# A change to a kernel

A Trainium2 kernel in raw Bass. Each change is traced through the code before it is run; then its result is given, and at the end why.

## The inputs

From the reference program:

~~~python
kernel_name = 'mk_adaln_attn_ffn_d1_seqx_r8_5ad9c4'
~~~

The reference program's inputs, by name, type and shape:

~~~text
x: float32 [128, 32, 256]
cond_2048: float32 [128, 256]
L0_cond_rms_weight: float32 [256]
L0_cond_Wk: float32 [256, 256]
L0_cond_Wo: float32 [256, 256]
L0_cond_ln_gamma: float32 [256]
L0_cond_ln_beta: float32 [256]
L0_attn_W_attn: float32 [256, 768]
L0_attn_b_attn: float32 [768]
L0_attn_W_proj: float32 [256, 256]
L0_attn_b_proj: float32 [256]
L0_cond2_W_ih: float32 [256, 768]
L0_cond2_W_hh: float32 [256, 768]
L0_cond2_b_ih: float32 [768]
L0_cond2_b_hh: float32 [768]
L0_ffn_weight: float32 [256, 256]
L0_ffn_scale_weight: float32 [256]
L0_ffn_bias: float32 [256]
~~~

## The kernel

This version passes the check below. Parts that the changes do not touch are left out, as marked.

~~~python
from contextlib import ExitStack
import numpy as np
import concourse.bass as bass
from concourse import mybir
ALU = mybir.AluOpType
ACT = mybir.ActivationFunctionType
AX_X = mybir.AxisListType.X
F32 = mybir.dt.float32
I32 = mybir.dt.int32
F32R = mybir.dt.float32r
B, S, E = 128, 32, 256
NH, HD = 32, 8
NBLK = 8
P = 128
C = E // P
TB = P // S
GT = 4
GB = GT * TB
NG = B // GB
# ... lines 20 to 25 left out
GC = GT * P
GH = 2
TH = GT // GH
HT = TH * S
VW = NQ * HD
MASKED = -10000.0
# ... lines 32 to 40 stand in the diff
FILL_OFFSET = {("r", 0): 0, ("z", 0): 0, ("r", 1): 1, ("z", 1): 1, ("n", 0): 2, ("n", 1): 3}
V_GAMMA, V_BETA, V_BPROJ, V_FFNB, V_BIH, V_BHH, V_BQ, V_BK, V_BV = 0, 2, 4, 6, 8, 14, 20, 22, 24
NVEC = 26
R_Q, R_RMS, R_FSC = range(3)
NROW = 3
def shape_constants():
# ... lines 47 to 52 left out
    member = np.zeros((P, MH), np.float32)
    share = np.zeros((P, GC), np.float32)
    for b in range(GB):
# ... lines 56 to 61 stand in the diff
K_ID, K_FILL, K_KEEP, K_KEY, K_MEMBER = 0, P, P + S, P + 2 * S, P + 2 * S + 1
K_SHARE = K_MEMBER + MH
K_HEAD_KEY = K_SHARE + GC
NCONST = K_HEAD_KEY + HG
def adaln_attn_gru_ffn(nc, x_tok, x_feat, cond_t, wkwo, wqkv, wp, wih, whh, wf, vecs, rows, consts, v_dram, out):
    ctx = ExitStack()
    with ctx:
        def sb(name, shape, dt=F32):
            return ctx.enter_context(nc.sbuf_tensor(name, shape, dt))
        def sem(name):
            return ctx.enter_context(nc.semaphore(name))
        xf = sb("xf", [P, C, NG, S, GB])
        yT_r = [sb(f"yT_r{k}", [P, C, GC], F32R) for k in range(2)]
# ... lines 75 to 80 left out
        blkT_even = sb("blkT_even", [P, C, GB, NBLK])
        blk_pair = sb("blk_pair", [P, C, NBLK, 2, GB])
        ssq = sb("ssq", [P, NG])
        dotq = sb("dotq", [P, NG])
        rinv = sb("rinv", [P, NG])
# ... lines 86 to 92 stand in the diff
        proj_r = sb("proj_r", [P, E], F32R)
        st = sb("st", [P, GT, 6])
        mv = sb("mv", [P, GT, 2])
        rstd = sb("rstd", [P, GT])
        centre = sb("centre", [P, GT])
        minus_half = sb("minus_half", [P, GT])
        minus_one = sb("minus_one", [P, GT])
# ... lines 100 to 107 left out
        vec = sb("vec", [P, NVEC])
# ... lines 109 to 111 left out
        b_qkv = sb("b_qkv", [P, 3 * C])
        b_out = sb("b_out", [P, C])
        kst = sb("kst", [P, NCONST])
        hT = sb("hT", [P, 2, C, B])
        w_qkv_r = [sb(f"w_qkv_r{k}", [P, C, 3 * E], F32R) for k in range(2)]
        with ExitStack() as first_group_only:
            w_qkv = first_group_only.enter_context(nc.sbuf_tensor("w_qkv", [P, C, 3 * E], F32))
# ... lines 119 to 122 left out
        with ExitStack() as attention_only:
# ... lines 124 to 128 left out
            sc = attention_only.enter_context(nc.sbuf_tensor("sc", [P, 2, NH * S], F32))
# ... lines 130 to 142 left out
        Q_COLS, K_COLS, V_COLS = (slice(m * E, (m + 1) * E) for m in range(3))
# ... lines 144 to 146 left out
        member = kst[:, K_MEMBER:K_MEMBER + MH]
        share = kst[:, K_SHARE:K_SHARE + GC]
        head_key = kst[:, K_HEAD_KEY:K_HEAD_KEY + HG]
        ps_s = ctx.enter_context(nc.psum_tensor("ps_s", [P, 1024], F32))
        ps_t = ctx.enter_context(nc.psum_tensor("ps_t", [P, 1024], F32))
        ps_o = ctx.enter_context(nc.psum_tensor("ps_o", [P, 512], F32))
        ps_m = ctx.enter_context(nc.psum_tensor("ps_m", [P, 512], F32))
        ps_a = ctx.enter_context(nc.psum_tensor("ps_a", [P, 1024], F32))
# ... lines 155 to 159 left out
        l_wp = sem("l_wp")
# ... lines 161 to 169 left out
        kw_out = sem("kw_out")
        kw_red = sem("kw_red")
        c_mean = sem("c_mean")
        c_pow = sem("c_pow")
        c_dot = sem("c_dot")
        c_row = sem("c_row")
# ... lines 176 to 187 stand in the diff
        proj_hi = sem("proj_hi")
        proj_lo = sem("proj_lo")
        r_mm = sem("r_mm")
# ... lines 191 to 196 stand in the diff
        centre_done = sem("centre_done")
        y_done = sem("y_done")
        yt_mm = sem("yt_mm")
        yt_hi = sem("yt_hi")
        yt_lo = sem("yt_lo")
# ... lines 202 to 204 left out
        beta_mm = sem("beta_mm")
        b_qkv_done = sem("b_qkv_done")
        bv_mm = sem("bv_mm")
        b_out_done = sem("b_out_done")
        q_mm = sem("q_mm")
        k_mm = sem("k_mm")
# ... lines 211 to 250 left out
        f_mm = sem("f_mm")
        f_out = sem("f_out")
        stored = [[sem(f"stored{q}_{m}") for m in range(C)] for q in range(2)]
# ... lines 254 to 267 stand in the diff
            return kw_ahead[:, k + 1, :] if k else kw_first[:, 1, :]
        def keys_and_outs(k):
            return kw_ahead[:, k % 2:k + 2:k + 1 - k % 2, :] if k else kw_first[:, :, :]
        def x_group(g):
            return x_tok[bass.ds(g * GT, GT), :, :].rearrange("t p e -> p t e")
        def gate_bank(which, m):
            return {"r": ps_s, "z": ps_t, "n": ps_a}[which][:, m * 512:(m + 1) * 512]
# ... lines 275 to 289 left out
        def _(sp):
# ... lines 291 to 308 left out
            def load_k(k, half):
                cols = slice(half * TH * P, (half + 1) * TH * P)
# ... lines 311 to 357 left out
            def store_last(half):
                f = QUADS - 1
                cols = slice(2 * half * B, (2 * half + 2) * B)
                sp.wait_ge(f_out, 4 * C * f + 4 * half + 4)
                sp.dma_start(out[f, :, :, cols], ost[:, f % 2, :, cols]).then_inc(stored[f % 2][half], DMA)
# ... lines 363 to 371 left out
        def _(pool):
            nc.gpsimd.memset(oT[:, :, :], 0.0).then_inc(warm_zeros, 1)
# ... lines 374 to 379 stand in the diff
            def inverse_std(k):
                pool.wait_ge(bn_done, 2 * k + 4)
                pool.wait_ge(y_done, GT * k)
                nc.gpsimd.tensor_tensor(rstd[:, :], mv[:, :, 1], eps_t[:, :], ALU.add).then_inc(eps_added, 1)
                nc.gpsimd.tensor_tensor(centre[:, :], mv[:, :, 0], minus_one[:, :], ALU.mult).then_inc(mean_neg, 1)
# ... lines 385 to 388 left out
                nc.gpsimd.tensor_tensor(centre[:, :], centre[:, :], rstd[:, :], ALU.mult).then_inc(centre_done, 1)
            def inverse_std_half(h):
                tiles = slice(h * TH, (h + 1) * TH)
# ... lines 392 to 394 left out
            def inverse_rms(j):
                cols = slice(CHAINS[j][0], CHAINS[j][-1] + 1)
                pool.wait_ge(c_mean, j + 1)
                nc.gpsimd.tensor_tensor(rinv[:, cols], rinv[:, cols], minus_half[:, 0:len(CHAINS[j])],
                                        ALU.pow).then_inc(c_pow, 1)
            def block_sums(k):
                pool.wait_ge(l_xf[k], DMA)
                if k > 1:
                    pool.wait_ge(kw_mm, k - 1)
                for c in range(C):
                    if k > 1:
                        pool.wait_ge(blk_sum, C * (k - 1) + c + 1)
                    four = xf[:, c, k, :, :].rearrange("p (n a w) b -> p n a w b", a=2, w=2)
                    nc.gpsimd.tensor_tensor(blk_pair[:, c, :, :, :], four[:, :, :, 0, :], four[:, :, :, 1, :],
                                            ALU.add).then_inc(blk_half, 1)
                for c in range(C):
                    pool.wait_ge(blk_half, C * (k - 1) + c + 1)
                    nc.gpsimd.tensor_tensor(blkT(k)[:, c, :, :].rearrange("p b n -> p n b"), blk_pair[:, c, :, 0, :],
                                            blk_pair[:, c, :, 1, :], ALU.add).then_inc(blk_sum, 1)
            def fill_ones():
# ... lines 415 to 417 left out
                nc.gpsimd.tensor_copy(ones[:, :, 0:HG], head_key.unsqueeze(1).to_broadcast([P, GT * TB * NQ, HG])
                                      ).then_inc(zeroed, 1)
# ... lines 420 to 431 stand in the diff
            def softmax_shift(n):
                _, kept, shifted, m = halves(n % 2)[1]
                pool.wait_ge(sc_max, 2 * n + 2)
                nc.gpsimd.tensor_tensor(shifted, kept, m.unsqueeze(2).to_broadcast([P, NH // 2, S]),
                                        ALU.subtract).then_inc(sc_sub[1], 1)
            def rest_of_gru_weights(i):
# ... lines 438 to 440 left out
                nc.gpsimd.tensor_tensor(w_r[1], w, w_r[0], ALU.subtract).then_inc(w_lo, 1)
            softmax_shift(0)
# ... lines 443 to 450 stand in the diff
                        block_sums(g + EARLY)
                    if i == 2 and g + 2 < NG:
                        inverse_std(g + 2)
                    if g == NG - 2 and i > 0:
                        rest_of_gru_weights(i - 1)
        @block.scalar
        def _(act):
            def copy_out(dst, src):
                return nc.scalar.activation(dst, src, ACT.Copy)
            def cond_out(k):
                act.wait_ge(kw_mm, k + 1)
                if k > 2:
                    act.wait_ge(kw_red, 2 * k - 2)
                copy_out(keys_and_outs(k), product_bank(k).rearrange("p (a e) -> p a e", a=2)).then_inc(kw_out, 1)
            def round_proj(k, bank, first=False):
                act.wait_ge(proj_mm, k + 1)
                if first:
# ... lines 468 to 474 stand in the diff
                nc.scalar.activation(cT[rows_j, :], cT[rows_j, :], ACT.Exp).then_inc(c_exp, 1)
            def normalise_tokens(k, tiles=range(GT)):
                act.wait_ge(std_done, k + 2 if k else tiles[0] // TH + 1)
                act.wait_ge(centre_done, k + 2 if k else tiles[0] // TH + 1)
                for i in tiles:
                    nc.scalar.activation(y[:, i, :], y[:, i, :], ACT.Identity, bias=centre[:, i:i + 1],
                                         scale=rstd[:, i:i + 1]).then_inc(y_done, 1)
            def round_y(k, c):
                act.wait_ge(yt_mm, C * k + c + 1)
                copy_out(yT_r[0][:, c, :], ps_a[:, c * 512:(c + 1) * 512]).then_inc(yt_hi, 1)
            def q_chunk(k, m):
                act.wait_ge(q_mm, C * k + m + 1)
                if m == 0 and k >= 2:
                    act.wait_ge(sc_mm, 2 * GT * (k - 1))
                nc.scalar.activation(qn[:, k % 2, m, :], ps_a[:, m * GC:(m + 1) * GC], ACT.Identity,
                                     bias=bq[:, m:m + 1], scale=SCALE).then_inc(q_out, 1)
# ... lines 491 to 504 left out
            def softmax_exp(n, p):
                for h in range(2):
                    act.wait_ge(sc_sub[h], n + 1)
                    part = sc[:, p, h * 512:(h + 1) * 512]
# ... lines 509 to 515 left out
            def attn_out(n):
                act.wait_ge(ot_mm, n + 1)
                copy_out(oT[:, :, :].rearrange("p c n -> p (c n)"), ps_m[:, 0:E]).then_inc(ot_out, 1)
            def round_weights(cols):
                for c in range(C):
                    nc.scalar.activation(w_qkv_r[0][:, c, cols], w_qkv[:, c, cols], ACT.Identity,
                                         scale=vec[:, V_GAMMA + c:V_GAMMA + c + 1]).then_inc(wqkv_hi, 1)
            act.wait_ge(warm_zeros, 1)
            copy_out(vbd[:, :, :, :, :].rearrange("p f h b n -> p (f h b) n"),
                     oT[:, 0, :].unsqueeze(1).to_broadcast([P, (HG + 1) * GH * TB, TH * VW])).then_inc(vbd_zero, 1)
            cond_out(0)
            act.wait_ge(l_small, 3 * DMA)
            copy_out(share_r[:, :], share).then_inc(share_ready, 1)
            copy_out(masked[:, :].rearrange("p (h k) -> p h k", k=S),
                     kst[:, K_FILL:K_FILL + S].unsqueeze(1).to_broadcast([P, NH, S])).then_inc(filled, 1)
            cond_exp(0)
            round_proj(0, proj_ps, first=True)
            act.wait_ge(l_qkv, DMA)
# ... lines 534 to 551 stand in the diff
            q_chunk(0, 1)
# ... lines 553 to 559 stand in the diff
                last_group = g + 1 == NG
# ... lines 561 to 573 stand in the diff
                    q_chunk(g + 1, 0)
                    q_chunk(g + 1, 1)
                if i == 1 and g + 2 < NG:
# ... lines 577 to 580 left out
                if i == 3 and g + 2 < NG:
# ... lines 582 to 600 left out
            def sigmoid(t, gate):
                dst, mm, done, b0 = {"r": (rg, g_r, s_r, 0), "z": (zg, g_z, s_z, 2)}[gate]
# ... lines 603 to 634 left out
        def _(dve):
            dve.wait_ge(l_xf[0], DMA)
            for c in range(C):
                nc.vector.tensor_reduce(blkT(0)[:, c, :, :].rearrange("p b n -> p n b"),
                                        xf[:, c, 0, :, :].rearrange("p (n w) b -> p n b w", w=S // NBLK),
                                        axis=AX_X, op=ALU.add).then_inc(blk_sum, 1)
            dve.wait_ge(l_small, 3 * DMA)
            nc.vector.tensor_tensor(wqr[:, :], row[:, R_Q, :], row[:, R_RMS, :], ALU.mult).then_inc(wq_done, 1)
            def cond_sums(k):
                keys, col = block_keys(k), slice(k, k + 1)
                dve.wait_ge(kw_out, k + 1)
                nc.vector.tensor_tensor_reduce(out=junk[:, 0, :], in0=keys, in1=keys, scale=1.0, scalar=0.0,
                                               op0=ALU.mult, op1=ALU.add, accum_out=ssq[:, col]).then_inc(kw_red, 1)
                nc.vector.tensor_tensor_reduce(out=junk[:, 1, :], in0=keys, in1=wqr[:, :], scale=1.0, scalar=0.0,
                                               op0=ALU.mult, op1=ALU.add, accum_out=dotq[:, col]).then_inc(kw_red, 1)
            def cond_mean(j):
                cols = slice(CHAINS[j][0], CHAINS[j][-1] + 1)
                dve.wait_ge(kw_red, 2 * CHAINS[j][-1] + 2)
                nc.vector.tensor_scalar(rinv[:, cols], ssq[:, cols], 1.0 / E, EPS, ALU.mult, ALU.add).then_inc(c_mean, 1)
# ... lines 654 to 696 stand in the diff
                    dve.wait_ge(yt_mm, C * k)
                dve.wait_ge(r_mm, 2 * k + h + 1)
                nc.vector.tensor_tensor(y[:, 2 * h:2 * h + 2, :].rearrange("p t e -> p (t e)"),
                                        xg[:, 2 * h:2 * h + 2, :].rearrange("p t e -> p (t e)"),
                                        banks[:, h * 512:(h + 1) * 512], ALU.add).then_inc(z_done, 1)
            def add_proj(k, banks):
# ... lines 703 to 713 stand in the diff
                    last = nc.vector.bn_aggr(mv[:, i, :], st[:, i, :])
                last.then_inc(bn_done, 1)
                part = slice(h * TH, (h + 1) * TH)
                dve.wait_ge(bn_done, 2 * h + 2)
                nc.vector.tensor_scalar(rstd[:, part], mv[:, part, 1], EPS, None, ALU.add).then_inc(eps_added, 1)
            def centre_half(h):
                part = slice(h * TH, (h + 1) * TH)
                dve.wait_ge(std_done, h + 1)
                nc.vector.scalar_tensor_tensor(centre[:, part], mv[:, part, 0], -1.0, rstd[:, part],
                                               ALU.mult, ALU.mult).then_inc(centre_done, 1)
# ... lines 724 to 734 left out
            def rest_of_weights(done, cols):
                for c in range(C):
                    dve.wait_ge(wqkv_hi, C * (done - 1) + c + 1)
                    nc.vector.scalar_tensor_tensor(
                        w_qkv_r[1][:, c, cols], w_qkv[:, c, cols], vec[:, V_GAMMA + c:V_GAMMA + c + 1],
                        w_qkv_r[0][:, c, cols], ALU.mult, ALU.subtract).then_inc(wqkv_lo, 1)
            def rest_of_y(k):
                for c in range(C):
# ... lines 743 to 753 stand in the diff
                    if not first:
                        dve.wait_ge(sc_sub[h], n)
                    dve.wait_ge(sc_mm, 2 * n + h + 1)
                    nc.vector.memset(carrier[:, h:h + 1], 0.0)
                    nc.vector.copy_predicated(kept, keep.unsqueeze(1).to_broadcast([P, NH // 2, S]),
                                              ps_s[:, h * 512:(h + 1) * 512].rearrange("p (h k) -> p h k", k=S)
                                              ).then_inc(sc_out, 1)
            def softmax_max(n, p):
                for h, kept, _, m in halves(p):
                    dve.wait_ge(sc_out, 2 * n + h + 1)
                    nc.vector.tensor_reduce(m, kept, axis=AX_X, op=ALU.max).then_inc(sc_max, 1)
            def softmax_shift(n, p):
                _, kept, shifted, m = halves(p)[0]
# ... lines 767 to 769 left out
            def normalise(n):
# ... lines 771 to 775 left out
                nc.vector.tensor_tensor(
                    on[:, :].rearrange("p (s q d) -> p q s d", q=NQ, s=HG), o5[:, :, 0:HG, :],
                    rden[:, :].rearrange("p (q s) -> p q s", s=HG).unsqueeze(3).to_broadcast([P, NQ, HG, HD]),
                    ALU.mult).then_inc(o_norm, 1)
            def residual(n, g, i):
                dve.wait_ge(x1_mm, n + 1)
                for c in range(C):
                    xs = xf[:, c, bass.ds(g, 1), :, i * TB:(i + 1) * TB].rearrange("p o t b -> p (o b) t")
                    nc.vector.scalar_tensor_tensor(
                        xs, ps_m[:, E + c * P:E + (c + 1) * P].rearrange("p (b t) -> p b t", b=TB),
                        b_out[:, c:c + 1], xs, ALU.add, ALU.add).then_inc(x1_out, 1)
            dve.wait_ge(wq_done, 1)
            cond_sums(0)
# ... lines 789 to 830 stand in the diff
                                        ALU.mult).then_inc(w_ready, 1)
                nc.vector.tensor_tensor(brz[:, :], vec[:, V_BIH:V_BIH + 4], vec[:, V_BHH:V_BHH + 4],
                                        ALU.add).then_inc(w_ready, 1)
            def tile_step(g, i):
                n = GT * g + i
# ... lines 836 to 857 stand in the diff
                    token_stats(g + 2)
# ... lines 859 to 866 stand in the diff
                    residual(n - 1, (n - 1) // GT, (n - 1) % GT)
# ... lines 868 to 873 stand in the diff
                    tile_step(g, i)
            normalise(NT - 1)
            residual(NT - 1, NG - 1, GT - 1)
            def state(t):
# ... lines 878 to 881 left out
                for c in range(C):
                    dve.wait_ge(s_r, C * t + c + 1)
                    nc.vector.scalar_tensor_tensor(rg[:, c, :], ps_o[:, c * B:(c + 1) * B],
                                                   vec[:, V_BHH + 4 + c:V_BHH + 5 + c], rg[:, c, :],
                                                   ALU.add, ALU.mult).then_inc(rh_done, 1)
# ... lines 887 to 902 left out
            def rest_of_state(t):
                f, part = t // 4, slice(t % 4 * B, (t % 4 + 1) * B)
# ... lines 905 to 907 left out
            def rest_of_input(u):
                for c in range(C):
                    dve.wait_ge(x_hi, C * u + c + 1)
                    lo, hi = (x_pair(x, c, u).rearrange("p (t g b) -> p t g b", t=2, g=NG)
# ... lines 912 to 950 left out
        def _(pe):
            def block_product(k, c):
                bank = product_bank(k)
# ... lines 954 to 958 left out
            def block_products(k):
                for c in range(C):
                    block_product(k, c)
            def cond_row(j):
                pe.wait_ge(c_dot, j + 1)
                nc.tensor.matmul(ps_o[0:len(CHAINS[j]), 320:320 + P], cs[:, CHAINS[j][0]:CHAINS[j][-1] + 1], ident,
# ... lines 965 to 976 stand in the diff
                for i in range(GT):
                    last = nc.tensor.matmul(banks[:, i * E:(i + 1) * E], share_r[:, i * P:(i + 1) * P],
                                            proj_r[:, :], start=True, stop=True)
                    if i % 2:
                        last.then_inc(r_mm, 1)
            def transpose_y(k):
                pe.wait_ge(z_done, 2 * k + 2)
                if 2 <= k < NG - EARLY + 2:
                    pe.wait_ge(kw_out, k + EARLY - 1)
                for c in range(C):
                    for i in range(GT):
                        pe.wait_ge(y_done, GT * k + i + 1)
# ... lines 989 to 1015 stand in the diff
                    if b == 1:
                        pe.wait_ge(yt_lo, C * k + C)
                    for c in range(C):
                        last = nc.tensor.matmul(bank, w_qkv_r[a][:, c, first_col + m * P:first_col + (m + 1) * P],
                                                yT_r[b][:, c, :], start=(a == b == c == 0), stop=(b == 1 and c == C - 1))
                last.then_inc(done, 1)
            def project_v(k, h):
                for i in (2 * h, 2 * h + 1):
                    for c in range(C):
                        for a, b in ((0, 0), (1, 0), (0, 1)):
                            last = nc.tensor.matmul(ps_a[:, i * E:(i + 1) * E], yT_r[a][:, c, i * P:(i + 1) * P],
# ... lines 1027 to 1042 stand in the diff
                                                b_qkv[:, 2 * C + c:2 * C + c + 1], start=(c == 0), stop=(c == C - 1))
                last.then_inc(bv_mm, 1)
            def work_ahead(k, i, h):
                if i == 0:
                    pe.wait_ge(yt_hi, C * k + C)
                    pe.wait_ge(yt_lo, C * k + h + 1)
                    project_qk(k, E, k_mm, h)
# ... lines 1050 to 1057 left out
            def scores(n, g, i, first=False):
# ... lines 1059 to 1062 left out
                for c in range(C):
                    for r in range(RH):
                        rows = slice(r * P // RH, (r + 1) * P // RH)
                        for b in range(TB):
                            cols = slice(i * P + b * S, i * P + (b + 1) * S)
# ... lines 1068 to 1098 left out
            def project_out(n):
                pe.wait_ge(ot_out, n + 1)
                for m in range(C):
                    for c in range(C):
                        last = nc.tensor.matmul(ps_m[:, E + m * P:E + (m + 1) * P], w_p[:, c, m * P:(m + 1) * P],
                                                oT[:, c, :], start=(c == 0), stop=(c == C - 1))
                last.then_inc(x1_mm, 1)
            def keep_warm(products):
                for _ in range(products):
                    nc.tensor.matmul(warm_ps, oT[:, 0, :], oT[:, :, :].rearrange("p c n -> p (c n)"),
                                     start=True, stop=True)
            pe.wait_ge(warm_zeros, 1)
# ... lines 1111 to 1152 stand in the diff
                    done = {"r": g_r, None: g_n, "z": g_z}[which]
                    col = {"r": 0, "z": E, None: 2 * E}[which]
                    for c in range(C):
                        for m in range(C):
                            dst = gate_part(which, m, t) if which else ps_o[:, m * B:(m + 1) * B]
                            last = nc.tensor.matmul(dst, w_hh[:, c, col + m * P:col + (m + 1) * P], old[:, c, :],
# ... lines 1159 to 1163 left out
            def tile_step(g, i):
                n = GT * g + i
                last_group, norm_ahead = g + 1 == NG, g + 2 < NG
                if i == 0 and not last_group:
                    transpose_y(g + 1)
# ... lines 1169 to 1187 stand in the diff
                if g + EARLY < NG and i == 3:
                    pe.wait_ge(v_out, 2 * g + 4)
                    block_products(g + EARLY)
# ... lines 1191 to 1198 stand in the diff
                    pe.wait_ge(sc_out, 2 * NT)
                    from_state(0, ("r",), first=True)
            for g in range(NG):
                for i in range(GT):
# ... lines 1203 to 1205 left out
            def exact_product(dst, w_r, col, rhs_r, first=True):
# ... lines 1207 to 1239 left out
            def ffn_last(half, bank):
                f = QUADS - 1
                cols = slice(2 * half * B, (2 * half + 2) * B)
# ... lines 1243 to 1335 left out
~~~

## The check

Each version is built for the chip and then run in the instruction-level simulator with its race detector on. The run must end, and the outputs must be finite and agree with the reference within bounds. A version can fail by a data race, a semaphore race, a deadlock, NaN or inf, wrong values, a read of memory that it has not written, or a refusal by the build. The simulator fills memory that was never written with NaN and refuses most reads of bytes that still belong to an earlier tile. The race detector takes semaphore waits and drains, with what follows from them, as order. Queue order serves between TensorE's matmuls and transposes, except in the row-tile case below; on another engine it does not order a compute instruction's write after an earlier compute instruction's read, whatever the distance. It also counts as data races, when nothing orders them, two engines on one PSUM bank and 32-partition quadrant, reads included; two matmuls from different row tiles of one tiling mode into one bank and quadrant; and two Pool instructions in which different Q7 cores both read or both write the same 16 partitions, the cores being counted from each operand's start partition. A wait on an engine's compute instruction covers its earlier compute instructions. Most reads of SBUF or PSUM bytes last written under another tensor's name are refused, padding included.

## Change 1, to the kernel above

~~~diff
--- before.py
+++ after.py
@@ -32,9 +32,11 @@
 EPS = 1e-6
 SCALE = float(np.float32(1.0) / np.sqrt(np.float32(HD)))
 QUADS = S // 4
-CHAINS = ((0,), (1,), (2, 3, 4), (5, 6, 7))
+CHAINS = ((0,), (1,), (2,), (3, 4, 5), (6, 7))
+CHAIN_AT = {0: 2, 1: 3, 4: 4}
+SUMS_AT = {(0, 0): 3, (0, 1): 4, (1, 0): 5, (2, 0): 6, (3, 0): 7}
 CW = max(len(c) for c in CHAINS)
-EARLY = 6
+EARLY = 5
 DMA = 16
 LO_ROW = 32
 MH = LO_ROW + GB
@@ -56,6 +58,7 @@
         for row in (b, LO_ROW + b):
             member[b * NBLK:(b + 1) * NBLK, row] = 1.0
             share[row, b * S:(b + 1) * S] = 1.0
+    member[:, GB:LO_ROW] = 1.0
     head_key = np.where(np.arange(P)[:, None] // S == np.arange(HG), key, 0.0)
     return np.ascontiguousarray(np.concatenate([np.eye(P), fill, keep, key, member, share, head_key], 1
                                                ).astype(np.float32))
@@ -86,7 +89,8 @@
         cs = sb("cs", [P, NG])
         cT = sb("cT", [CW, P])
         cmx = sb("cmx", [CW, GB])
-        csum = sb("csum", [CW, GB])
+        share_inv = sb("share_inv", [P, 1])
+        one = sb("one", [P, 1])
         wcol = sb("wcol", [P, NG])
         ra = sb("ra", [P, MH])
         share_r = sb("share_r", [P, GC], F32R)
@@ -176,12 +180,11 @@
         c_max = sem("c_max")
         c_sub = sem("c_sub")
         c_exp = sem("c_exp")
-        c_sum = sem("c_sum")
-        c_inv = sem("c_inv")
-        c_wt = sem("c_wt")
         c_col = sem("c_col")
         weights_kept = sem("weights_kept")
         ra_ready = sem("ra_ready")
+        share_mm = sem("share_mm")
+        share_done = sem("share_done")
         share_ready = sem("share_ready")
         proj_zero = sem("proj_zero")
         proj_mm = sem("proj_mm")
@@ -191,6 +194,7 @@
         z_done = sem("z_done")
         bn_done = sem("bn_done")
         pool_consts = sem("pool_consts")
+        one_ready = sem("one_ready")
         eps_added = sem("eps_added")
         std_done = sem("std_done")
         mean_neg = sem("mean_neg")
@@ -254,14 +258,14 @@
         block = ctx.enter_context(nc.Block())
         proj_ps = ps_a[0:MH, 0:E]
         proj_ps_1 = ps_s[0:MH, 0:E]
-        shift_ps = ps_s[:, 0:3 * C]
-        bias_ps = ps_s[:, 3 * C:4 * C]
+        shift_ps = (ps_s[:, 512:512 + C], ps_s[:, 0:C], ps_o[:, 460:460 + C])
+        bias_ps = ps_o[:, 464:464 + C]
+        share_ps = ps_o[0:MH, 470:471]
         warm_ps = ps_s[:, 512:768]
         def blkT(k):
             return (blkT_even, blkT_odd)[k % 2]
         def product_bank(k):
-            return {0: ps_a[:, 0:512], 1: ps_m[:, :], 2: ps_t[:, 0:512], 3: ps_t[:, 512:1024],
-                    4: ps_s[:, 512:1024], 5: ps_m[:, :]}.get(k, ps_a[:, 0:512])
+            return {1: ps_m[:, :], 2: ps_t[:, 0:512], 3: ps_m[:, :], 4: ps_m[:, :]}.get(k, ps_a[:, 0:512])
         def block_keys(k):
             return kw_ahead[:, k % 2, :] if k else kw_first[:, 0, :]
         def block_outs(k):
@@ -374,6 +378,7 @@
             nc.gpsimd.memset(minus_half[:, :], -0.5).then_inc(pool_consts, 1)
             nc.gpsimd.memset(minus_one[:, :], -1.0).then_inc(pool_consts, 1)
             nc.gpsimd.memset(eps_t[:, :], EPS).then_inc(pool_consts, 1)
+            nc.gpsimd.memset(one[:, :], 1.0).then_inc(one_ready, 1)
             nc.gpsimd.memset(proj_r[:, :].bitcast(F32), 0.0).then_inc(proj_zero, 1)
             nc.gpsimd.memset(kbd[:, :, :, :], 0.0).then_inc(zeroed, 1)
             pool.wait_ge(pool_consts, 3)
@@ -420,12 +425,11 @@
             inverse_rms(0)
             block_sums(1)
             block_sums(2)
-            block_sums(3)
             inverse_std_half(0)
             inverse_std_half(1)
             inverse_rms(1)
+            block_sums(3)
             block_sums(4)
-            block_sums(5)
             fill_ones()
             inverse_rms(2)
             inverse_std(1)
@@ -443,8 +447,8 @@
             for g in range(NG):
                 for i in range(GT):
                     n = GT * g + i
-                    if i == 0 and g == 2:
-                        inverse_rms(3)
+                    if i == 0 and g in (1, 4):
+                        inverse_rms(CHAIN_AT[g])
                     if n + 1 < NT:
                         softmax_shift(n + 1)
                     if i == 1 and g + EARLY < NG:
@@ -468,7 +472,8 @@
                     act.wait_ge(proj_zero, 1)
                 else:
                     act.wait_ge(r_mm, 2 * k)
-                copy_out(proj_r[0:MH, :], bank).then_inc(proj_hi, 1)
+                act.wait_ge(share_done, k + 1)
+                nc.scalar.activation(proj_r[0:MH, :], bank, ACT.Identity, scale=share_inv[0:MH, :]).then_inc(proj_hi, 1)
             def cond_exp(j):
                 rows_j = slice(0, len(CHAINS[j]))
                 act.wait_ge(c_sub, j + 1)
@@ -534,18 +539,16 @@
             round_weights(K_COLS)
             round_weights(Q_COLS)
             cond_out(1)
+            round_weights(V_COLS)
             normalise_tokens(0, (0, 1))
-            round_weights(V_COLS)
+            cond_out(2)
             normalise_tokens(0, (2, 3))
-            cond_out(2)
             round_y(0, 0)
             round_y(0, 1)
-            cond_out(3)
             cond_exp(1)
             act.wait_ge(b_qkv_done, 1)
             k_chunk(0, 0)
             k_chunk(0, 1)
-            cond_out(4)
             round_proj(1, proj_ps_1)
             act.wait_ge(w_ready, 1)
             q_chunk(0, 0)
@@ -553,7 +556,7 @@
             v_half(0, 0)
             v_half(0, 1)
             normalise_tokens(1)
-            cond_out(5)
+            cond_out(3)
             softmax_exp(0, 0)
             def tile_step(g, i):
                 n = GT * g + i
@@ -561,13 +564,15 @@
                 if i == 0 and not last_group:
                     round_y(g + 1, 0)
                     round_y(g + 1, 1)
+                if n == 0:
+                    cond_out(4)
                 if n > 0:
                     attn_out(n - 1)
                 probs_out(n)
                 if i == 0 and not last_group:
                     k_chunk(g + 1, 0)
-                if i == 0 and g in (0, 2):
-                    cond_exp(2 + g // 2)
+                if i == 0 and g in CHAIN_AT:
+                    cond_exp(CHAIN_AT[g])
                 if i == 0 and not last_group:
                     k_chunk(g + 1, 1)
                 if i == 1 and not last_group:
@@ -654,43 +659,40 @@
             def cond_scores(j):
                 cols = slice(CHAINS[j][0], CHAINS[j][-1] + 1)
                 dve.wait_ge(c_pow, j + 1)
-                nc.vector.tensor_tensor(cs[:, cols], dotq[:, cols], rinv[:, cols], ALU.mult).then_inc(c_dot, 1)
+                if len(CHAINS[j]) == 1:
+                    nc.vector.tensor_scalar(cs[:, cols], dotq[:, cols], rinv[:, cols], None, ALU.mult).then_inc(c_dot, 1)
+                else:
+                    nc.vector.tensor_tensor(cs[:, cols], dotq[:, cols], rinv[:, cols], ALU.mult).then_inc(c_dot, 1)
             def chain_rows(j):
                 w = len(CHAINS[j])
                 return (w, ps_o[0:w, 320:320 + P].rearrange("g (b n) -> g b n", n=NBLK),
-                        cT[0:w, :].rearrange("g (b n) -> g b n", n=NBLK), cmx[0:w, :], csum[0:w, :])
+                        cT[0:w, :].rearrange("g (b n) -> g b n", n=NBLK), cmx[0:w, :])
             def cond_shift(j):
-                w, row_ps, cTv, top, _ = chain_rows(j)
+                w, row_ps, cTv, top = chain_rows(j)
                 dve.wait_ge(c_row, j + 1)
                 nc.vector.tensor_reduce(top, row_ps, axis=AX_X, op=ALU.max).then_inc(c_max, 1)
                 dve.wait_ge(c_max, j + 1)
                 nc.vector.tensor_tensor(cTv, row_ps, top.unsqueeze(2).to_broadcast([w, GB, NBLK]),
                                         ALU.subtract).then_inc(c_sub, 1)
-            def cond_normalise(j):
-                w, _, cTv, _, total = chain_rows(j)
-                dve.wait_ge(c_exp, j + 1)
-                nc.vector.tensor_reduce(total, cTv, axis=AX_X, op=ALU.add).then_inc(c_sum, 1)
-                dve.wait_ge(c_sum, j + 1)
-                nc.vector.reciprocal(total, total).then_inc(c_inv, 1)
-                dve.wait_ge(c_inv, j + 1)
-                nc.vector.tensor_tensor(cTv, cTv, total.unsqueeze(2).to_broadcast([w, GB, NBLK]),
-                                        ALU.mult).then_inc(c_wt, 1)
             def keep_weights(j):
                 dve.wait_ge(c_col, j + 1)
                 nc.vector.tensor_copy(wcol[:, CHAINS[j][0]:CHAINS[j][-1] + 1],
                                       ps_o[:, 320 + P:320 + P + len(CHAINS[j])]).then_inc(weights_kept, 1)
             def select_blocks(k):
-                if k < 2:
+                if k < 3:
                     dve.wait_ge(c_col, k + 1)
                     weights = ps_o[:, 320 + P:321 + P]
                 else:
-                    dve.wait_ge(weights_kept, 1 if k < 5 else 2)
+                    dve.wait_ge(weights_kept, 1 if k < 6 else 2)
                     weights = wcol[:, k:k + 1]
                 nc.vector.tensor_scalar(ra[:, :], member, weights, None, ALU.mult).then_inc(ra_ready, 1)
+            def invert_share(k):
+                dve.wait_ge(share_mm, k + 1)
+                nc.vector.reciprocal(share_inv[0:MH, :], share_ps).then_inc(share_done, 1)
             def rest_of_proj(k, bank):
                 dve.wait_ge(proj_hi, k + 1)
-                nc.vector.tensor_tensor(proj_r[LO_ROW:MH, :], bank[LO_ROW:MH, :], proj_r[LO_ROW:MH, :],
-                                        ALU.subtract).then_inc(proj_lo, 1)
+                nc.vector.scalar_tensor_tensor(proj_r[LO_ROW:MH, :], bank[LO_ROW:MH, :], share_inv[LO_ROW:MH, :],
+                                               proj_r[LO_ROW:MH, :], ALU.mult, ALU.subtract).then_inc(proj_lo, 1)
             def add_proj_half(k, h, banks):
                 if h == 0:
                     dve.wait_ge(l_xg, DMA * (k + 1))
@@ -703,11 +705,12 @@
                 for h in range(2):
                     add_proj_half(k, h, banks)
             def token_stats_half(h):
-                tiles = range(h * TH, (h + 1) * TH)
                 dve.wait_ge(z_done, h + 1)
-                for i in tiles:
+                for i in range(h * TH, (h + 1) * TH):
                     last = nc.vector.bn_stats(st[:, i, :], y[:, i, :])
                 last.then_inc(bn_done, 1)
+            def variance_half(h):
+                tiles = range(h * TH, (h + 1) * TH)
                 dve.wait_ge(bn_done, 2 * h + 1)
                 nc.vector.memset(carrier[:, 2:3], 0.0)
                 for i in tiles:
@@ -743,11 +746,13 @@
                     dve.wait_ge(yt_hi, C * k + c + 1)
                     nc.vector.tensor_tensor(yT_r[1][:, c, :], ps_a[:, c * 512:(c + 1) * 512], yT_r[0][:, c, :],
                                             ALU.subtract).then_inc(yt_lo, 1)
-            def all_biases():
-                dve.wait_ge(beta_mm, 1)
-                nc.vector.tensor_tensor(b_qkv[:, :], shift_ps, vec[:, V_BQ:V_BQ + 3 * C],
+            def shifted_bias(part, order):
+                cols = slice(part * C, (part + 1) * C)
+                dve.wait_ge(beta_mm, order)
+                nc.vector.tensor_tensor(b_qkv[:, cols], shift_ps[part], vec[:, V_BQ + part * C:V_BQ + (part + 1) * C],
                                         ALU.add).then_inc(b_qkv_done, 1)
-                dve.wait_ge(b_qkv_done, 1)
+            def scaled_query_bias():
+                dve.wait_ge(b_qkv_done, 2)
                 nc.vector.tensor_scalar(bq[:, :], b_qkv[:, 0:C], SCALE, None, ALU.mult).then_inc(w_ready, 1)
             def softmax_mask(n, p, first=False):
                 for h, kept, _, _ in halves(p):
@@ -789,42 +794,45 @@
             cond_mean(0)
             cond_scores(0)
             cond_shift(0)
-            cond_normalise(0)
             select_blocks(0)
+            invert_share(0)
             rest_of_proj(0, proj_ps)
             add_proj_half(0, 0, ps_a)
             token_stats_half(0)
+            variance_half(0)
             add_proj_half(0, 1, ps_a)
+            token_stats_half(1)
             centre_half(0)
-            token_stats_half(1)
+            variance_half(1)
             cond_sums(1)
             centre_half(1)
             cond_mean(1)
-            all_biases()
             rest_of_weights(1, K_COLS)
             cond_scores(1)
-            rest_of_weights(2, Q_COLS)
+            shifted_bias(1, 1)
             rest_of_y(0)
             cond_shift(1)
+            shifted_bias(0, 2)
+            scaled_query_bias()
+            rest_of_weights(2, Q_COLS)
+            select_blocks(1)
             cond_sums(2)
-            cond_normalise(1)
-            cond_sums(3)
-            select_blocks(1)
-            dve.wait_ge(bv_mm, 1)
-            nc.vector.tensor_tensor(b_out[:, :], bias_ps, vec[:, V_BPROJ:V_BPROJ + C],
-                                    ALU.add).then_inc(b_out_done, 1)
+            cond_mean(2)
+            invert_share(1)
             rest_of_weights(3, V_COLS)
             rest_of_proj(1, proj_ps_1)
-            cond_sums(4)
-            cond_mean(2)
+            cond_scores(2)
             add_proj(1, ps_t)
             token_stats(1)
             mean_and_variance(1)
-            cond_scores(2)
+            shifted_bias(2, 3)
             dve.wait_ge(filled, 1)
             softmax_mask(0, 0, first=True)
             softmax_max(0, 0)
             softmax_shift(0, 0)
+            dve.wait_ge(bv_mm, 1)
+            nc.vector.tensor_tensor(b_out[:, :], bias_ps, vec[:, V_BPROJ:V_BPROJ + C],
+                                    ALU.add).then_inc(b_out_done, 1)
             def gru_constants():
                 dve.wait_ge(l_gru, 4 * DMA)
                 nc.vector.tensor_tensor(w_f[:, :, :], w_f[:, :, :], row[:, R_FSC, :].unsqueeze(1).to_broadcast([P, C, E]),
@@ -836,22 +844,20 @@
                 norm_ahead = g + 2 < NG
                 if n > 0:
                     normalise(n - 1)
-                if i == 0 and g + 5 < NG:
-                    cond_sums(g + 5)
-                if i == 0 and g == 2:
-                    cond_mean(3)
-                if i == 1 and g in (0, 2):
-                    cond_normalise(2 + g // 2)
+                if (g, i) in SUMS_AT:
+                    cond_sums(SUMS_AT[g, i])
+                if i == 0 and g in (1, 4):
+                    cond_mean(CHAIN_AT[g])
                 if n + 1 < NT:
                     softmax_mask(n + 1, (n + 1) % 2)
                 if i == 0 and g + 1 < NG:
                     rest_of_y(g + 1)
                 if norm_ahead and i == 2:
                     add_proj(g + 2, ps_a)
-                if i == 0 and g == 2:
-                    cond_scores(3)
-                if i == 1 and g in (0, 2):
-                    keep_weights(2 + g // 2)
+                if i == 0 and g in (1, 4):
+                    cond_scores(CHAIN_AT[g])
+                if i == 1 and g in (1, 4):
+                    keep_weights(CHAIN_AT[g])
                 if norm_ahead and i == 1:
                     select_blocks(g + 2)
                 if norm_ahead and i == 2:
@@ -859,8 +865,8 @@
                 if n + 1 < NT:
                     softmax_max(n + 1, (n + 1) % 2)
                     softmax_shift(n + 1, (n + 1) % 2)
-                if i == 0 and g in (0, 2):
-                    cond_shift(2 + g // 2)
+                if i == 0 and g in CHAIN_AT:
+                    cond_shift(CHAIN_AT[g])
                 if norm_ahead and i == 2:
                     mean_and_variance(g + 2)
                 if n > 0:
@@ -868,6 +874,7 @@
                 if g == 1 and i == 3:
                     gru_constants()
                 if norm_ahead and i == 1:
+                    invert_share(g + 2)
                     rest_of_proj(g + 2, proj_ps)
             for g in range(NG):
                 for i in range(GT):
@@ -965,12 +972,13 @@
                                  start=True, stop=True).then_inc(c_row, 1)
             def cond_col(j):
                 w = len(CHAINS[j])
-                pe.wait_ge(c_wt, j + 1)
+                pe.wait_ge(c_exp, j + 1)
                 nc.tensor.matmul(ps_o[:, 320 + P:320 + P + w], cT[0:w, :], ident[0:w, 0:w],
                                  start=True, stop=True).then_inc(c_col, 1)
             def batch_proj(k, bank):
                 pe.wait_ge(kw_out, k + 1)
                 pe.wait_ge(ra_ready, k + 1)
+                nc.tensor.matmul(share_ps, ra[:, :], one[:, :], start=True, stop=True).then_inc(share_mm, 1)
                 nc.tensor.matmul(bank, ra[:, :], block_outs(k), start=True, stop=True).then_inc(proj_mm, 1)
             def spread_proj(k, banks):
                 pe.wait_ge(proj_lo, k + 1)
@@ -989,27 +997,26 @@
                         last = nc.tensor.transpose(ps_a[:, c * 512 + i * P:c * 512 + (i + 1) * P],
                                                    y[:, i, c * P:(c + 1) * P], ident)
                     last.then_inc(yt_mm, 1)
-            def transpose_first_y():
+            def transpose_first_y(h):
                 pe.wait_ge(z_done, 2)
-                for i in range(GT):
+                for i in range(h * TH, (h + 1) * TH):
                     pe.wait_ge(y_done, i + 1)
                     for c in range(C):
                         last = nc.tensor.transpose(ps_a[:, c * 512 + i * P:c * 512 + (i + 1) * P],
                                                    y[:, i, c * P:(c + 1) * P], ident)
                         if i == GT - 1:
                             last.then_inc(yt_mm, 1)
-            def first_keys():
+            def first_keys(lo):
                 pe.wait_ge(yt_hi, C)
-                for lo in range(2):
-                    for m in range(C):
-                        pe.wait_ge(yt_lo, C if lo else m + 1)
-                        for a, b in (((0, 0), (1, 0)), ((0, 1),))[lo]:
-                            for c in range(C):
-                                last = nc.tensor.matmul(ps_a[:, m * GC:(m + 1) * GC],
-                                                        w_qkv_r[a][:, c, E + m * P:E + (m + 1) * P], yT_r[b][:, c, :],
-                                                        start=(a == b == c == 0), stop=(b == 1 and c == C - 1))
-                        if lo:
-                            last.then_inc(k_mm, 1)
+                for m in range(C):
+                    pe.wait_ge(yt_lo, C if lo else m + 1)
+                    for a, b in (((0, 0), (1, 0)), ((0, 1),))[lo]:
+                        for c in range(C):
+                            last = nc.tensor.matmul(ps_a[:, m * GC:(m + 1) * GC],
+                                                    w_qkv_r[a][:, c, E + m * P:E + (m + 1) * P], yT_r[b][:, c, :],
+                                                    start=(a == b == c == 0), stop=(b == 1 and c == C - 1))
+                    if lo:
+                        last.then_inc(k_mm, 1)
             def project_qk(k, first_col, done, m):
                 bank = ps_a[:, m * GC:(m + 1) * GC]
                 for a, b in ((0, 0), (1, 0), (0, 1)):
@@ -1027,16 +1034,14 @@
                                                     w_qkv_r[b][:, c, 2 * E:3 * E], start=(a == b == c == 0),
                                                     stop=(b == 1 and c == C - 1))
                 last.then_inc(v_mm, 1)
-            def norm_shift():
-                for part in range(3):
-                    for m in range(C):
-                        for c in range(C):
-                            last = nc.tensor.matmul(shift_ps[:, part * C + m:part * C + m + 1],
-                                                    w_qkv[:, c, part * E + m * P:part * E + (m + 1) * P],
-                                                    vec[:, V_BETA + c:V_BETA + c + 1], start=(c == 0), stop=(c == C - 1))
+            def norm_shift(part):
+                for m in range(C):
+                    for c in range(C):
+                        last = nc.tensor.matmul(shift_ps[part][:, m:m + 1], w_qkv[:, c, part * E + m * P:part * E + (m + 1) * P],
+                                                vec[:, V_BETA + c:V_BETA + c + 1], start=(c == 0), stop=(c == C - 1))
                 last.then_inc(beta_mm, 1)
             def value_bias():
-                pe.wait_ge(b_qkv_done, 1)
+                pe.wait_ge(b_qkv_done, 3)
                 for m in range(C):
                     for c in range(C):
                         last = nc.tensor.matmul(bias_ps[:, m:m + 1], w_p[:, c, m * P:(m + 1) * P],
@@ -1111,42 +1116,44 @@
             keep_warm(8)
             pe.wait_ge(l_kwo, DMA)
             block_products(0)
-            keep_warm(4)
+            keep_warm(5)
             pe.wait_ge(l_small, 3 * DMA)
             cond_row(0)
-            keep_warm(4)
+            keep_warm(2)
             cond_col(0)
-            pe.wait_ge(kw_out, 1)
+            pe.wait_ge(one_ready, 1)
             batch_proj(0, proj_ps)
             block_product(1, 0)
             pe.wait_ge(share_ready, 1)
             spread_proj(0, ps_a)
             block_product(1, 1)
+            block_products(2)
             pe.wait_ge(l_qkv, DMA)
-            norm_shift()
-            block_products(2)
-            block_products(3)
-            transpose_first_y()
+            norm_shift(1)
+            transpose_first_y(0)
+            keep_warm(3)
+            transpose_first_y(1)
             cond_row(1)
-            block_products(4)
+            norm_shift(0)
             pe.wait_ge(wqkv_lo, C)
-            first_keys()
+            first_keys(0)
             cond_col(1)
-            pe.wait_ge(l_wp, DMA)
-            value_bias()
+            first_keys(1)
+            pe.wait_ge(b_qkv_done, 2)
+            batch_proj(1, proj_ps_1)
             pe.wait_ge(wqkv_lo, 2 * C)
             work_ahead(0, 1, 0)
-            pe.wait_ge(b_out_done, 1)
-            batch_proj(1, proj_ps_1)
+            pe.wait_ge(kw_out, 3)
+            spread_proj(1, ps_t)
             work_ahead(0, 1, 1)
-            pe.wait_ge(kw_out, 4)
-            spread_proj(1, ps_t)
             pe.wait_ge(wqkv_lo, 3 * C)
             work_ahead(0, 2, 0)
             work_ahead(0, 2, 1)
-            pe.wait_ge(kw_out, 5)
+            norm_shift(2)
             scores(0, 0, 0, first=True)
-            block_products(5)
+            block_products(3)
+            pe.wait_ge(l_wp, DMA)
+            value_bias()
             def from_state(t, gates, first=False):
                 old = hT[:, (t + 1) % 2, :, :]
                 for which in gates:
@@ -1169,19 +1176,24 @@
                 if n + 1 < NT:
                     scores(n + 1, (n + 1) // GT, (n + 1) % GT)
                 if n == 1:
-                    pe.wait_ge(kw_out, EARLY)
+                    pe.wait_ge(kw_out, 5)
                 if n > 0:
                     transpose_attn(n - 1)
                 if norm_ahead and i == 2:
                     pe.wait_ge(q_out, 2 * g + 4)
                     spread_proj(g + 2, ps_a)
+                if n == 0:
+                    pe.wait_ge(kw_out, 4)
+                    block_products(4)
                 transpose_probs(n, n % 2, first=(n == 0))
-                if i == 1 and g in (0, 2):
-                    cond_col(2 + g // 2)
+                if i == 1 and g in CHAIN_AT:
+                    cond_col(CHAIN_AT[g])
                 if n > 0:
                     project_out(n - 1)
-                if i == 0 and g in (0, 2):
-                    cond_row(2 + g // 2)
+                if n == 0:
+                    pe.wait_ge(b_out_done, 1)
+                if i == 0 and g in CHAIN_AT:
+                    cond_row(CHAIN_AT[g])
                 if i < 3 and not last_group:
                     work_ahead(g + 1, i, 0)
                     work_ahead(g + 1, i, 1)
@@ -1191,8 +1203,10 @@
                 if norm_ahead and i == 1:
                     pe.wait_ge(q_out, 2 * g + 3)
                     batch_proj(g + 2, proj_ps)
-                if i == 0 and g in (0, 2):
-                    pe.wait_ge(c_sub, 3 + g // 2)
+                if i == 0 and g in CHAIN_AT:
+                    pe.wait_ge(c_sub, CHAIN_AT[g] + 1)
+                if norm_ahead and i == 1:
+                    pe.wait_ge(share_done, g + 3)
                 probs_v(n, g, i)
                 if n == NT - 1:
                     pe.wait_ge(l_gru, 4 * DMA)
~~~

### Trace

1. The diff in order.
- Constants: `CHAINS` becomes five chains, `EARLY` 5, plus `CHAIN_AT` and `SUMS_AT`. `member[:, GB:LO_ROW]` becomes 1.
- SBUF and semaphores: `csum` goes, `share_inv` and `one` come. Three semaphores go (`c_sum`, `c_inv`, `c_wt`) and three come (`share_mm`, `share_done`, `one_ready`).
- PSUM: `shift_ps` splits into ps_s bank 1, ps_s bank 0 and ps_o 460:462. `bias_ps` is ps_o 464:466 and `share_ps` ps_o column 470. Products 3 and 4 move to ps_m.
- Pool: memset of `one`, and moved `block_sums` and `inverse_rms`.
- ACT: `round_proj` scales by `share_inv`, and `cond_out` moves.
- DVE: `cond_normalise` is replaced by `invert_share`, biases come in three parts, stats are split.
- PE: a share matmul in `batch_proj`, split `norm_shift`, `first_keys` and `transpose_first_y`, and new waits.

2. Arithmetic of late normalisation. GB = 16, LO_ROW = 32, MH = 48. `cT` stays exp(score − max). `ra = member * weights`, and `matmul(share_ps, ra, one)` gives [48,1] sums. Rows 0..15 and 32..47 hold one batch's sum, at least 1 because its maximum contributes exp(0). Would rows 16..31 give 1/0? They are now all ones, so their sum is positive. Their `proj_r` rows are finite, and `share` has nonzero rows only at b and 32+b, so they add zero. High is round(bank·inv); low is bank·inv − high on partitions 32..47, all operands starting at 32. The result is the old quotient.

3. New operands. `one` is memset on Pool, and `pe.wait_ge(one_ready, 1)` precedes `batch_proj(0)`. `reciprocal` reads PSUM into SBUF on DVE, which is legal. `scalar_tensor_tensor` has one PSUM tensor and an SBUF scalar. The one-column `tensor_scalar` takes `rinv` as a [P,1] pointer. SBUF does not grow.

4. `share_inv` hazards. RAW: ACT waits `share_done` k+1, and DVE's low part waits `proj_hi` k+1, which follows it. Can `invert_share(1)` overwrite what `rest_of_proj(0)` still reads, on the same engine? It waits `share_mm` 2; PE issues that after `spread_proj(0)`, which waited `proj_lo` 1. Later k is the same: `spread_proj(k-1)` in tile (k-3,2) comes before `batch_proj(k)` in tile (k-2,1).

5. ps_o in the prologue, where PE against DVE on one bank counts as a race; the Trainium skill's PSUM page says to guard by bank and quadrant.
- cond_row(0), then cond_col(0) waits `c_exp` 1, after `c_sub` 1 and so after DVE's reads.
- share(0) waits `ra_ready` 1, after DVE read column 448.
- The inverse read is closed by `proj_lo` 1 in spread_proj(0), before cond_row(1).
- cond_col(1) waits `c_exp` 2, share(1) `ra_ready` 2, and `proj_lo` 2 precedes norm_shift(2).
- shifted_bias(2,3) waits `beta_mm` 3; value_bias waits `b_qkv_done` 3; the next ps_o write, cond_row(2), follows `pe.wait_ge(b_out_done, 1)`.
- probs_v(0) follows `c_sub` 3.
No gap appears. The accumulation groups in this bank run one after another, so a start flag disturbs no open group.

6. ps_o in the loop. Tile (0,1): `select_blocks(2)` waits `c_col` 3 and reads column 448; `batch_proj(2)` waits `ra_ready` 3; PE then waits `share_done` 3 before probs_v(1). Tile (1,1): chain 3 is kept (`weights_kept` 1) before select 3, and `ra_ready` 4 covers it. Tile (4,1): chain 4 gives `weights_kept` 2, and k = 6 waits 2. k = 5 waits 1, in chain (3,4,5). `transpose_attn`'s waits on the normalise read are in left-out lines; the passing code already wrote cond_col at that same place.

7. ps_s. Bank 0: norm_shift(1), then DVE at `beta_mm` 1. Bank 1: keep_warm(3), norm_shift(0), then DVE at `beta_mm` 2. `pe.wait_ge(b_qkv_done, 2)` precedes batch_proj(1) into bank 0, so both reads are over. scores(0) follows `proj_lo` 2. No warm-up product is printed after norm_shift(0).

8. ps_m and ps_t. Product 1 in ps_m is copied by kw_out 2; product 3 is issued after `kw_out` 3. Product 4 waits `kw_out` 4, and transpose_attn(0) follows `kw_out` 5. Product 2 in ps_t is copied by kw_out 3, before spread_proj(1, ps_t).

9. Key slots k%2 of `kw_ahead`. `cond_out(3)` waits kw_red 4 (sums 0, 1), `cond_out(4)` 6, `cond_out(5)` 8 (sum 3 at tile (0,0)), `cond_out(7)` 12 (sum 5 at (1,0)). The outs slots k+1 are distinct.

10. Bias counts. K is first, so ACT's `b_qkv_done` 1 covers K columns; Q is second and `bq` waits 2; `w_ready` 1 is still bq. V is third. bn_done runs 1, 2, 3, 4, and `variance_half(h)` waits 2h+1 and then 2h+2, which match.

11. Deadlock in the prologue. DVE at select_blocks(1) needs cond_col(1); PE reaches it after first_keys(0), needing `wqkv_lo` 2 and `yt_lo`, both earlier on DVE. PE's batch_proj(1) needs select 1. ACT's round_proj(1) needs `share_done` 2; DVE gets there through cond_sums(2), where cond_out(2) comes early on ACT. cond_scores(2) needs Pool's inverse_rms(2), which follows block_sums(4); that needs kw_mm 3 from block_products(2), issued before the first transposes. DVE's wait for `bv_mm` follows softmax_shift(0); value_bias needs block_products(3) and `b_qkv_done` 3, both available. No cycle.

12. Deadlock in the loop. Tile 0: cond_out(4) stands before probs_out(0) on ACT; PE issues product 4 before transpose_probs(0), and `kw_out` 4 comes from ACT's prologue. Tile (g,1): the new `share_done` g+3 wait precedes probs_v; DVE before invert_share needs, among others, probs_v(n-1), scores(n+1) and project_out(n-1), all three earlier on PE. Tile (1,0): `cond_mean(3)` needs kw_out 6 from product 5 of tile (0,3). The ACT line for that copy is left out, as are its neighbours.

13. Does late `norm_shift(2)` read `w_qkv` after its space is reused? `sc` is first written after DVE passed `beta_mm` 3. The other allocations and SP loads that may share the space are in left-out lines and are not guessed at.

14. Forecast. The printed lines show no fault. The riskiest new access is DVE's read of `share_ps` in the ps_o bank that probs_v writes; `pe.wait_ge(share_done, g + 3)` closes it. Next is the share_inv rewrite, closed by the proj_lo wait ahead of share_mm. The remaining doubt is left-out reuse of w_qkv. A pass is expected.

Verdict before the run: it passes the check (chance of passing: 80 in 100).

### Result

The version passed the check.

## Why change 1 passed

A near version failed with a data race:

~~~text
PsumBankConflict: PSUM bank conflict (core 0): PE WRITE(ps_s) and the earlier DVE READ(ps_s) both use PSUM bank 0, partitions 0-31, and nothing orders them: the earlier instruction is DVE instruction #39 and engine PE is only synchronized with DVE instructions through #38.
Prior Instruction I-1789 : DVE TensorTensor wait:S[beta_mm]>=1 out=[dt.float32@b_qkv_set+2:[[6, 128], [1, 2]]] in=[dt.float32@ps_s_set+2:[[1024, 128], [1, 2]], dt.float32@vec_set+22:[[26, 128], [1, 2]]] op=AluOpType.add  update:S[b_qkv_done]++1
[cut]
~~~

From that version to this one:

~~~diff
--- before.py
+++ after.py
@@ -259,6 +259,5 @@
         proj_ps = ps_a[0:MH, 0:E]
         proj_ps_1 = ps_s[0:MH, 0:E]
-        qk_shift_ps = ps_s[:, 0:2 * C]
-        v_shift_ps = ps_o[:, 460:460 + C]
+        shift_ps = (ps_s[:, 512:512 + C], ps_s[:, 0:C], ps_o[:, 460:460 + C])
         bias_ps = ps_o[:, 464:464 + C]
         share_ps = ps_o[0:MH, 470:471]
@@ -750,7 +749,6 @@
             def shifted_bias(part, order):
                 cols = slice(part * C, (part + 1) * C)
-                source = qk_shift_ps[:, cols] if part < 2 else v_shift_ps
                 dve.wait_ge(beta_mm, order)
-                nc.vector.tensor_tensor(b_qkv[:, cols], source, vec[:, V_BQ + part * C:V_BQ + (part + 1) * C],
+                nc.vector.tensor_tensor(b_qkv[:, cols], shift_ps[part], vec[:, V_BQ + part * C:V_BQ + (part + 1) * C],
                                         ALU.add).then_inc(b_qkv_done, 1)
             def scaled_query_bias():
@@ -1038,8 +1036,7 @@
                 last.then_inc(v_mm, 1)
             def norm_shift(part):
-                dst = qk_shift_ps[:, part * C:(part + 1) * C] if part < 2 else v_shift_ps
                 for m in range(C):
                     for c in range(C):
-                        last = nc.tensor.matmul(dst[:, m:m + 1], w_qkv[:, c, part * E + m * P:part * E + (m + 1) * P],
+                        last = nc.tensor.matmul(shift_ps[part][:, m:m + 1], w_qkv[:, c, part * E + m * P:part * E + (m + 1) * P],
                                                 vec[:, V_BETA + c:V_BETA + c + 1], start=(c == 0), stop=(c == C - 1))
                 last.then_inc(beta_mm, 1)
~~~

The tightest place is the query and key shift. PE issues `norm_shift(1)`, then reaches `norm_shift(0)` with its last wait on DVE being `cond_row(1)`'s `pe.wait_ge(c_dot, j + 1)`. That covers DVE through `cond_scores(1)`, the instruction just before `shifted_bias(1, 1)`. So DVE may still be reading the key shift while PE writes the query shift.

What keeps it right is `shift_ps = (ps_s[:, 512:512 + C], ps_s[:, 0:C], ps_o[:, 460:460 + C])`. The query shift sits in bank 1 of `ps_s`, the key shift in bank 0. The next printed PE write to bank 0, `batch_proj(1, proj_ps_1)`, follows `pe.wait_ge(b_qkv_done, 2)`.

The near version had `qk_shift_ps = ps_s[:, 0:2 * C]`, both shifts in bank 0. Its message names the DVE read that waits `beta_mm` 1 and writes `b_qkv` from offset 2, which is `shifted_bias(1, 1)`, as DVE #39, with PE synchronized through #38. The PE instruction is cut, but after `norm_shift(1)` the only printed PE write to bank 0 of `ps_s` ahead of `pe.wait_ge(b_qkv_done, 2)` is `norm_shift(0)`. Disjoint columns do not help: the deciding rule, two engines on one bank and quadrant with nothing ordering them, is in the message and in the Trainium skill's PSUM page.

On a chip. No chip run of this version is shown, and a pass in the simulator leaves that open.

The trace in hindsight. The forecast was right. Step 7 decided it: it put `norm_shift(1)` in bank 0 and `norm_shift(0)` in bank 1, and closed bank 0 by `b_qkv_done` 2. It did not say that PE lacks a wait on the key read before `norm_shift(0)`, which is why the bank split is essential.

Step 4 has one false word: "Later k is the same: `spread_proj(k-1)` in tile (k-3,2)". For k = 2 no such tile exists; `spread_proj(1, ps_t)` stands in the prologue, still ahead of `batch_proj(2)`, so the conclusion holds.

Steps 6, 12 and 13 rested partly on left-out lines: the `transpose_attn` waits, the later `cond_out` calls and the reuse of `w_qkv`. The pass settles these for the simulator.

To carry over. When a change splits one group of PSUM results into parts that PE writes and DVE reads in turn, check for each later PE write that its bank differs from the one DVE is still reading, or that a wait covers that read; different columns of one bank and quadrant are not enough.
